# A change to a kernel

A Trainium2 kernel in raw Bass. Each change is traced through the code before it is run; then its result is given, and at the end why.

## The inputs

From the reference program:

~~~python
kernel_name = 'mk_xattn_ffn_d1_seqx_r4_9cdcb7'
~~~

The reference program's inputs, by name, type and shape:

~~~text
x: float32 [16, 128, 1024]
ctx_4096: float32 [16, 128, 1024]
L0_ffn_gate_codes: int32 [2752, 1024]
L0_ffn_gate_scales: float32 [2752, 16]
L0_ffn_up_codes: int32 [2752, 1024]
L0_ffn_up_scales: float32 [2752, 16]
L0_ffn_down_codes: int32 [1024, 2752]
L0_ffn_down_scales: float32 [1024, 43]
~~~

## The kernel

This version passes the check below. Parts that the changes do not touch are left out, as marked.

~~~python
from contextlib import ExitStack
import concourse.bass as bass
from concourse import mybir
F32 = mybir.dt.float32
F32R = mybir.dt.float32r
I32 = mybir.dt.int32
BF16 = mybir.dt.bfloat16
ALU = mybir.AluOpType
ACT = mybir.ActivationFunctionType
AX = mybir.AxisListType
P = 128
HEADS = 8
BLOCK = 64
EPS = 1e-5
WIDE = 512
XS = 2
LR = 4
LINES = [(0.30380716919898987, 1.1266502141952515), (0.1301555633544922, 0.12570476531982422),
         (0.09966795146465302, 0.014562471769750118), (0.09105003625154495, 0.0),
         (0.08134990185499191, -0.0017696022987365723), (0.09180294722318649, -0.02929653413593769),
         (0.12190717458724976, -0.16882604360580444), (0.2770431637763977, -1.2163453102111816)]
CENTRE = 7.0
class Turn:
    def __init__(self, p, k):
        self.n = p * XS + k
        self.slot = k % XS
        self.round = p + k // XS
class Steps:
    def __init__(self, sem):
        self.sem, self.base, self.local = sem, 0, 0
    def mark(self, ins):
        ins.then_inc(self.sem, 1)
        self.local += 1
        return self.base + self.local
    def enter(self, p, per, first=0):
        start = self.base + self.local - first * per
        self.base, self.local, self.start, self.per = p * per + start, 0, start, per
    def leave(self, end):
        assert self.local == self.per, (self.local, self.per)
        self.base, self.local = self.start + end * self.per, 0
def wait(eng, sem, value):
    if not (isinstance(value, int) and value <= 0):
        eng.wait_ge(sem, value)
def xattn_ffn(nc, x, ctx, gu_codes, gu_scales, d_codes, d_scales, out):
    B, C, N = x.shape
    T = B * C
    GU = gu_codes.shape[0]
    KT = d_codes.shape[0]
    HT = N // P
    TB = T // WIDE
    TT = T // P
    HALF = P // 2
    QT = WIDE // P
    FULL = KT - 1
    ITEM = HT * P
    assert C == P and ITEM == N and GU == 2 * FULL + 1 and N == 2 * WIDE and T == TB * WIDE
    assert B % XS == 0 and FULL % 2 == 1 and TB == 4
    NI = GU + KT
    x1_dram = nc.dram_tensor("x1_scratch", (B, P, N), F32).ap()
    wd_dram = nc.dram_tensor("wd_scratch", (KT, P, N), F32).ap()
    inter_dram = nc.dram_tensor("inter_scratch", (TT, P, KT, P), F32).ap()
    with ExitStack() as st:
        def sb(name, shape, dt):
            return st.enter_context(nc.sbuf_tensor(name, shape, dt))
        def sem(name):
            return st.enter_context(nc.semaphore(name))
        R1 = sb("R1", [P, 2 * HT * T], F32R)
        R2 = sb("R2", [P, 8 * ITEM], F32R)
        F = sb("F", [P, 15 * N], F32)
# ... lines 70 to 74 left out
        bn = sb("bn", [P, 2, 6], F32)
        bn2 = sb("bn2", [P, 2, 6], F32)
        mv = sb("mv", [P, 2], F32)
        mv2 = sb("mv2", [P, 2], F32)
        veps = sb("veps", [P, 1], F32)
        veps2 = sb("veps2", [P, 1], F32)
        rstd = sb("rstd", [P, 1], F32)
        rstd2 = sb("rstd2", [P, 1], F32)
        nmr = sb("nmr", [P, 1], F32)
        nmr2 = sb("nmr2", [P, 1], F32)
# ... lines 85 to 89 left out
        banks = [st.enter_context(nc.psum_tensor(f"bank{i}", [P, 2, WIDE], F32)) for i in range(4)]
        xh = R1[:, 0:HT * T].rearrange("p (t n) -> p t n", t=HT)
        xl = R1[:, HT * T:2 * HT * T].rearrange("p (t n) -> p t n", t=HT)
        wgu = R2[:, :].rearrange("p (s q g n) -> p s q g n", s=2, q=2, g=2)
        def f(i, n=1):
            return F[:, i * N:(i + n) * N]
# ... lines 96 to 103 left out
        xs, cs = [f(13), f(0)], [f(14), f(1)]
        x1 = [f(2), f(3)]
        expq, expk, expkT, ctxT, softq, x2, rdenw = [f(4 + i) for i in range(7)]
        pT1, pT2, pT3 = [banks[i][:, :, :].rearrange("p a n -> p (a n)") for i in range(3)]
        pDen = banks[3][:, 0, 0:HT * HEADS]
        pKV = banks[3][:, 1, 0:P]
        HW = KT * WIDE
        IT = KT * P
        wdh = R1[:, 0:HW].rearrange("p (k n) -> p k n", k=KT)
        wdl = R1[:, HW:2 * HW].rearrange("p (k n) -> p k n", k=KT)
        ih = [R1[:, 2 * HW:2 * HW + IT], R1[:, 2 * HW + 2 * IT:2 * HW + 3 * IT]]
        il = [R1[:, 2 * HW + IT:2 * HW + 2 * IT], R2[:, 0:IT]]
        it = [R2[:, IT:2 * IT].bitcast(F32), F[:, 17 * WIDE:17 * WIDE + IT]]
        FS = 17
        stage = [F[:, k * WIDE:(k + 1) * WIDE] for k in range(FS)] + \
                [R2[:, 2 * IT + (k - FS) * WIDE:2 * IT + (k - FS + 1) * WIDE].bitcast(F32) for k in range(FS, KT)]
        free = FS * WIDE + IT
        xo = [F[:, free + s * WIDE:free + (s + 1) * WIDE] for s in range(2)]
        yo = [F[:, free + (2 + s) * WIDE:free + (3 + s) * WIDE] for s in range(2)]
        assert 2 * HW + 3 * IT <= 2 * HT * T and 2 * IT + (KT - FS) * WIDE <= 8 * ITEM
        assert free + 4 * WIDE <= 15 * N
        GROUPS = [(0, 4), (4, 8), (8, 12), (12, FS), (FS, KT)]
        consts_ready = sem("consts_ready")
        x_in = [sem(f"x_in{s}") for s in range(XS)]
        ctx_in = [sem(f"ctx_in{s}") for s in range(XS)]
        x1_stored = [sem(f"x1_stored{s}") for s in range(XS)]
        veps_ready, rstd_ready, nmr_ready = sem("veps_ready"), sem("rstd_ready"), sem("nmr_ready")
        veps2_ready, rstd2_ready = sem("veps2_ready"), sem("rstd2_ready")
        kmax_ready, expq_ready, expk_ready = sem("kmax_ready"), sem("expq_ready"), sem("expk_ready")
        ctx_turned, ctxT_ready = sem("ctx_turned"), sem("ctxT_ready")
        expk_turned, expkT_ready = sem("expk_turned"), sem("expkT_ready")
        den_done, rden_ready, rdenw_ready = sem("den_done"), sem("rden_ready"), sem("rdenw_ready")
        rksum_ready, rden_turned = sem("rksum_ready"), sem("rden_turned")
        kv_done, kvs_ready, softq_ready = sem("kv_done"), sem("kvs_ready"), sem("softq_ready")
        attn_done, x1_ready, x2_ready = sem("attn_done"), sem("x1_ready"), sem("x2_ready")
        x2_turned, xh_ready, xl_ready = sem("x2_turned"), sem("xh_ready"), sem("xl_ready")
# ... lines 140 to 144 left out
        gate_done, up_done, silu_ready = sem("gate_done"), sem("up_done"), sem("silu_ready")
        blocks_done = sem("blocks_done")
        up_copied = sem("up_copied")
        inter_stored = [sem(f"inter_stored{s}") for s in range(2)]
        stage_in = [sem(f"stage_in{g}") for g in range(len(GROUPS))]
        wdh_ready, wdl_ready = sem("wdh_ready"), sem("wdl_ready")
        inter_in = [sem(f"inter_in{s}") for s in range(2)]
        x1_in = [sem(f"x1_in{s}") for s in range(2)]
        ih_ready, il_ready = sem("ih_ready"), sem("il_ready")
        down_step, y_ready = sem("down_step"), sem("y_ready")
        y_stored = [sem(f"y_stored{s}") for s in range(2)]
        dve_step = sem("dve_step")
        pool_step = sem("pool_step")
        NCONST = 3
        LOOPS = B // XS - 1
        PAIRS = FULL // 2
        TILES = 2 * TT
        def stages(p, k):
            i = p * XS + k
            if not isinstance(i, int):
                return Turn(p, k), Turn(p, k - 1), Turn(p, k - 2)
            return [Turn(p, k - d) if 0 <= i - d < B else None for d in range(3)]
        block = st.enter_context(nc.Block())
        @block.sync
        def _(sp):
            def load_codes(n, slot, src):
                sp.dma_start(codes[slot], src).then_inc(codes_in[slot], 16)
            def load_scales(n, slot, src):
                sp.dma_start(scales[slot], src.unsqueeze(1).to_broadcast([2, BLOCK, ITEM])).then_inc(scales_in[slot], 16)
            def at(a, i):
                return a[i] if isinstance(i, int) else a[bass.ds(i, 1)].rearrange("o p n -> (o p) n")
            def load_item(n, slot, cod, scl, i):
                wait(sp, code7_ready, n - 1)
                load_codes(n, slot, at(cod, i))
                wait(sp, w_ready, n - 1)
                load_scales(n, slot, at(scl, i))
            def load_x(t):
                sp.dma_start(xs[t.slot], at(x, t.n)).then_inc(x_in[t.slot], 16)
            def load_ctx(t):
                sp.dma_start(cs[t.slot], at(ctx, t.n)).then_inc(ctx_in[t.slot], 16)
            load_item(0, 0, gu_codes, gu_scales, 0)
            load_item(1, 1, gu_codes, gu_scales, 1)
# ... lines 187 to 190 left out
            load_ctx(Turn(0, 1))
            def mixer_turn(p, k, load):
                b, new = Turn(p, k - 1), Turn(p, k + 1)
                if load:
                    sp.wait_ge(ctx_turned, b.n + 1)
                    sp.wait_ge(expk_ready, b.n + 1)
                    load_ctx(new)
                sp.wait_ge(x1_ready, b.n + 1)
                if load:
                    load_x(new)
                sp.dma_start(at(x1_dram, b.n), x1[b.slot]).then_inc(x1_stored[b.slot], 16)
            mixer_turn(0, 1, True)
            with sp.Fori(0, LOOPS - 1) as p:
                for k in range(2, 2 + XS):
                    mixer_turn(p, k, True)
            for k in range(2, 2 + XS + 1):
                mixer_turn(LOOPS - 1, k, k == 2)
            sp.wait_ge(xl_ready, B)
            for s in range(XS):
                sp.wait_ge(x1_stored[s], B // XS * 16)
            load_item(2, 0, d_codes, d_scales, 0)
            load_item(3, 1, gu_codes, gu_scales, 2)
            def store_block(c, tb, rows=None):
                s = tb % 2
                sp.wait_ge(blocks_done, c * TB + tb + 1 + TB)
                if rows is None:
                    dst = inter_dram[tb * QT:(tb + 1) * QT, :, bass.ds(c, 1), :].rearrange("q p o n -> p (q o) n")
                    sp.dma_start(dst, inter[s].rearrange("p (q n) -> p q n", q=QT)).then_inc(inter_stored[s], 16)
                    return
                for a in range(2):
                    dst = inter_dram[tb * QT:(tb + 1) * QT, a * HALF:(a + 1) * HALF, c, :].rearrange("q p n -> p q n")
                    sp.dma_start(dst, inter[s][0:HALF, :].rearrange("p (q n) -> p q n", q=QT)).then_inc(inter_stored[s], 16)
            def store_wd(c, par):
                sp.wait_ge(w_ready, c * 3 + 3)
                sp.dma_start(at(wd_dram, c), w[par]).then_inc(wd_stored[par], 16)
# ... lines 226 to 242 left out
            sp.wait_ge(w_ready, NI)
            sp.dma_start(wd_dram[KT - 1], w[0]).then_inc(wd_stored[0], 16)
            store_block(c, 2)
            store_block(c, 3)
            sp.wait_ge(wd_stored[0], 16 * (FULL // 2 + 2))
            sp.wait_ge(wd_stored[1], 16 * (FULL // 2))
            def load_stage(half, g):
                a, b = GROUPS[g]
                src = wd_dram[a:b, :, half * WIDE:(half + 1) * WIDE].rearrange("k p n -> p k n")
                if a < FS:
                    dst = F[:, a * WIDE:b * WIDE].rearrange("p (k n) -> p k n", n=WIDE)
                else:
                    dst = R2[:, 2 * IT:2 * IT + (b - a) * WIDE].bitcast(F32).rearrange("p (k n) -> p k n", n=WIDE)
                sp.dma_start(dst, src).then_inc(stage_in[g], 16)
            for g in range(len(GROUPS) - 1):
                load_stage(0, g)
            for tb in range(TB):
                store_block(FULL, tb, HALF)
            sp.wait_ge(gate_done, TB * KT)
            load_stage(0, len(GROUPS) - 1)
            for s in range(2):
                sp.wait_ge(inter_stored[s], 16 * (2 * FULL + 4))
            def load_tile(t, slot, half):
                g = t + half * TT
                wait(sp, il_ready, g - 1)
                dst = it[slot].rearrange("p (k n) -> p k n", k=KT)
                src = inter_dram[t] if isinstance(t, int) else \
                    inter_dram[bass.ds(t, 1)].rearrange("o p k n -> (o p) k n")
                sp.dma_start(dst, src).then_inc(inter_in[slot], 16)
            def load_x1(t, slot, half):
                sp.dma_start(xo[slot], at(x1_dram, t)[:, half * WIDE:(half + 1) * WIDE]).then_inc(x1_in[slot], 16)
            def store_y(t, slot, half):
                sp.wait_ge(y_ready, t + half * TT + 1)
                sp.dma_start(at(out, t)[:, half * WIDE:(half + 1) * WIDE], yo[slot]).then_inc(y_stored[slot], 16)
            for half in range(2):
                for t in range(2):
                    load_tile(t, t, half)
                    if half:
                        store_y(TT - 2 + t, t, half - 1)
                    load_x1(t, t, half)
                if half == 0:
                    for g in range(len(GROUPS)):
                        sp.wait_ge(wdl_ready, GROUPS[g][1])
                        load_stage(1, g)
                with sp.Fori(0, TT // 2 - 1) as q:
# ... lines 288 to 294 left out
            for s in range(2):
                sp.wait_ge(y_stored[s], 16 * TT)
        @block.gpsimd
        def _(pool):
            own = Steps(pool_step)
            m = [own.mark(nc.gpsimd.memset(a, v)) for a, v in
                 ((ident[:, :], 0.0), (headmask[:, :], 1.0), (headsel[:, :], 1.0), (halfneg[:, :], -0.5), (one[:, :], 1.0))]
            pool.wait_ge(pool_step, m[-1])
            nc.gpsimd.affine_select(out=ident[:, :], in_=ident[:, :], compare_op=ALU.not_equal, fill=1.0, base=0,
                                    pattern=[[-1, P]], channel_multiplier=1).then_inc(consts_ready, 1)
            D = P // HEADS
            for a, cols in ((headmask[:, :].rearrange("p (h d) -> p h d", h=HEADS), D), (headsel[:, :].unsqueeze(2), 1)):
                k = own.mark(nc.gpsimd.affine_select(out=a, in_=a, compare_op=ALU.is_ge, fill=0.0, base=0,
                                                     pattern=[[-D, HEADS], [0, cols]], channel_multiplier=1))
                pool.wait_ge(pool_step, k)
                nc.gpsimd.affine_select(out=a, in_=a, compare_op=ALU.is_ge, fill=0.0, base=D - 1,
                                        pattern=[[D, HEADS], [0, cols]], channel_multiplier=-1).then_inc(consts_ready, 1)
            def power(src_ready, n, dst, src, ready):
                pool.wait_ge(src_ready, n + 1)
                nc.gpsimd.tensor_tensor(dst, src, halfneg[:, :], ALU.pow).then_inc(ready, 1)
            def mixer_turn(p, k):
                a, b, _ = stages(p, k)
                if a:
                    power(veps_ready, a.n, rstd[:, :], veps[:, :], rstd_ready)
                if b:
                    power(veps2_ready, b.n, rstd2[:, :], veps2[:, :], rstd2_ready)
                if a:
                    pool.wait_ge(rden_ready, a.n + 1)
                    wait(pool, rden_turned, a.n)
                    nc.gpsimd.tensor_tensor(rdenw.rearrange("p (t d) -> p t d", d=D),
                                            rden[:, :].unsqueeze(2).to_broadcast([P, HT * HEADS, D]),
                                            one[:, :].unsqueeze(2).to_broadcast([P, HT * HEADS, D]),
                                            ALU.mult).then_inc(rdenw_ready, 1)
            mixer_turn(0, 0)
            mixer_turn(0, 1)
            with pool.Fori(0, LOOPS) as p:
                for k in range(2, 2 + XS):
                    mixer_turn(p, k)
            mixer_turn(LOOPS, 2)
            mixer_turn(LOOPS, 3)
        def lines_of(act, n, s, middle=None):
            act.wait_ge(code7_ready, n + 1)
            for q in range(8):
                if q < LR:
                    wait(act, lines_merged, (n - 1) * 6 + [4, 4, 5, 6][q])
                else:
                    act.wait_ge(lines_merged, n * 6 + [1, 1, 2, 3][q - LR])
                slope, offset = LINES[q]
                nc.scalar.activation(lines[q % LR], code7[s], ACT.Copy, bias=offset, scale=slope).then_inc(line_ready, 1)
                if q == LR - 1 and middle:
                    middle()
        @block.scalar
        def _(act):
            def hi_of(n, s, c, g, par):
                act.wait_ge(w_ready, n + 1)
                wait(act, up_done, (c - 1) * TB)
                nc.scalar.activation(wgu[:, par, 0, g], w[s], ACT.Copy).then_inc(wh_ready, 1)
            def mixer_turn(p, k):
                a, _, c = stages(p, k)
                if c:
                    act.wait_ge(x2_turned, c.n + 1)
                    dst = xh[:, :, c.n * P:(c.n + 1) * P] if isinstance(c.n, int) else xh[:, :, bass.ds(c.n * P, P)]
                    nc.scalar.copy(dst, pT2.rearrange("p (t n) -> p t n", t=HT)).then_inc(xh_ready, 1)
                if a:
                    act.wait_ge(nmr_ready, a.n + 1)
                    wait(act, softq_ready, a.n)
                    nc.scalar.activation(expq, xs[a.slot], ACT.Exp, bias=nmr[:, :], scale=rstd[:, :]).then_inc(expq_ready, 1)
                    act.wait_ge(kmax_ready, a.n + 1)
                    wait(act, expk_turned, a.n)
                    wait(act, rksum_ready, a.n)
                    nc.scalar.activation(expk, cs[a.slot], ACT.Exp, bias=nkmax[:, :], accum_out=ksum[:, :]).then_inc(expk_ready, 1)
                    act.wait_ge(ctx_turned, a.n + 1)
                    wait(act, kv_done, a.n)
                    nc.scalar.copy(ctxT, pT2).then_inc(ctxT_ready, 1)
                    act.wait_ge(expk_turned, a.n + 1)
                    nc.scalar.copy(expkT, pT1).then_inc(expkT_ready, 1)
            lines_of(act, 0, 0)
            hi_of(0, 0, 0, 0, 0)
            lines_of(act, 1, 1)
            hi_of(1, 1, 0, 1, 0)
# ... lines 375 to 381 left out
            def silu_of(c, tb):
                act.wait_ge(gate_done, c * TB + tb + 1)
                act.wait_ge(blocks_done, c * TB + tb - 1 + TB)
                nc.scalar.activation(silu[tb % 2], banks[tb][:, 0, :], ACT.Silu).then_inc(silu_ready, 1)
            def chunk_pair(p):
                for j in range(2):
                    c = p * 2 + j
                    n = p * 6 + 2 + 3 * j
                    lines_of(act, n, j)
                    silu_of(c, 0)
                    lines_of(act, n + 1, 1 - j)
                    silu_of(c, 1)
                    lines_of(act, n + 2, j, lambda: hi_of(n + 1, 1 - j, c + 1, 0, 1 - j))
                    hi_of(n + 2, j, c + 1, 1, 1 - j)
                    silu_of(c, 2)
                    silu_of(c, 3)
# ... lines 398 to 409 left out
            for tb in range(TB):
                s = tb % 2
                act.wait_ge(gate_done, FULL * TB + tb + 1)
                act.wait_ge(blocks_done, FULL * TB + tb - 1 + TB)
                nc.scalar.activation(silu[s][0:HALF, :], banks[tb][0:HALF, 0, :], ACT.Silu).then_inc(silu_ready, 1)
                act.wait_ge(inter_stored[s], 16 * (2 * FULL + 2 * (tb // 2)))
                nc.scalar.copy(inter[s][0:HALF, :], banks[tb][HALF:P, 0, :]).then_inc(up_copied, 1)
            def split_weights(half):
                for g, (a, b) in enumerate(GROUPS):
                    act.wait_ge(stage_in[g], 16 * (half + 1))
                    for k in range(a, b):
                        if half:
                            act.wait_ge(down_step, KT * (TT - 1) + k + 1)
                        nc.scalar.copy(wdh[:, k, :], stage[k]).then_inc(wdh_ready, 1)
            def split_tile(t, slot, half):
                g = t + half * TT
                act.wait_ge(inter_in[slot], 16 * (g // 2 + 1) if isinstance(g, int) else tile_round(t, half))
                wait(act, down_step, (g - 1) * KT)
                nc.scalar.copy(ih[slot], it[slot]).then_inc(ih_ready, 1)
            act.wait_ge(gate_done, TB * KT)
            for half in range(2):
                split_tile(0, 0, half)
                split_weights(half)
                split_tile(1, 1, half)
                with act.Fori(0, TT // 2 - 1) as q:
                    def tile_round(t, half):
                        return q * 16 + 16 * (half * TT // 2 + 2)
                    for s in range(2):
                        split_tile(q * 2 + 2 + s, s, half)
        @block.vector
        def _(dve):
            own = Steps(dve_step)
            def after(token):
                dve.wait_ge(dve_step, token)
            for i in range(TB):
                nc.vector.memset(bn[:, 0, i:i + 1], 0.0).then_inc(blocks_done, 1)
            def centre(n, s):
                dve.wait_ge(codes_in[s], centre_round(n))
                nc.vector.tensor_scalar(code7[s], codes[s], CENTRE, None, ALU.subtract).then_inc(code7_ready, 1)
            def centre_round(n):
                return 16 * (n // 2 + 1)
            def merge(n, s, round_, middle=None, w_free=None):
# ... lines 452 to 471 left out
                dve.wait_ge(scales_in[s], round_)
                vt.tensor_tensor(w[s], w[s], scales[s], ALU.mult).then_inc(w_ready, 1)
            def lo_of(m, s, g, par):
                dve.wait_ge(wh_ready, m + 1)
                nc.vector.tensor_tensor(wgu[:, par, 1, g], w[s], wgu[:, par, 0, g].bitcast(F32), ALU.subtract).then_inc(wl_ready, 1)
            for n in range(2):
                centre(n, n)
                merge(n, n, 16)
                dve.wait_ge(w_ready, n + 1)
                lo_of(n, n, n, 0)
            def stats(src, bn_, mv_, veps_, ready):
                for i in range(2):
                    nc.vector.bn_stats(bn_[:, i, :], src[:, i * WIDE:(i + 1) * WIDE])
                dve.drain()
                after(own.mark(nc.vector.bn_aggr(mv_[:, :], bn_[:, :, :].rearrange("p a n -> p (a n)"))))
                nc.vector.tensor_scalar(veps_[:, :], mv_[:, 1:2], EPS, None, ALU.add).then_inc(ready, 1)
            def mixer_turn(p, k):
                a, b, c = stages(p, k)
                if b:
                    dve.wait_ge(kv_done, b.n + 1)
                    dve.wait_ge(rksum_ready, b.n + 1)
                    nc.vector.scalar_tensor_tensor(kvs[:, :], pKV, rksum[:, :], headmask[:, :], ALU.mult, ALU.mult).then_inc(kvs_ready, 1)
                    dve.wait_ge(rden_turned, b.n + 1)
                    nc.vector.tensor_tensor(softq, expq, pT3, ALU.mult).then_inc(softq_ready, 1)
                if c:
                    dve.wait_ge(xh_ready, c.n + 1)
                    if isinstance(c.n, int):
                        h, l = (v[:, :, c.n * P:(c.n + 1) * P] for v in (xh, xl))
                    else:
                        h, l = (v[:, :, bass.ds(c.n * P, P)] for v in (xh, xl))
                    nc.vector.tensor_tensor(l, pT2.rearrange("p (t n) -> p t n", t=HT), h.bitcast(F32), ALU.subtract).then_inc(xl_ready, 1)
                if a:
                    dve.wait_ge(x_in[a.slot], (a.round + 1) * 16)
                    stats(xs[a.slot], bn, mv, veps, veps_ready)
                    dve.wait_ge(ctx_in[a.slot], (a.round + 1) * 16)
                    nc.vector.tensor_reduce(nkmax[:, :], cs[a.slot], AX.X, ALU.max, negate=True).then_inc(kmax_ready, 1)
                    dve.wait_ge(rstd_ready, a.n + 1)
                    nc.vector.scalar_tensor_tensor(nmr[:, :], mv[:, 0:1], -1.0, rstd[:, :], ALU.mult, ALU.mult).then_inc(nmr_ready, 1)
                if b:
                    dve.wait_ge(attn_done, b.n + 1)
                    if c:
                        dve.wait_ge(x1_stored[b.slot], b.round * 16)
                    nc.vector.tensor_tensor(x1[b.slot], xs[b.slot], pT1, ALU.add).then_inc(x1_ready, 1)
                    dve.wait_ge(x1_ready, b.n + 1)
                    stats(x1[b.slot], bn2, mv2, veps2, veps2_ready)
                if a:
                    dve.wait_ge(den_done, a.n + 1)
                    nc.vector.reciprocal(rden[:, :], pDen).then_inc(rden_ready, 1)
                    dve.wait_ge(expk_ready, a.n + 1)
                    nc.vector.reciprocal(rksum[:, :], ksum[:, :]).then_inc(rksum_ready, 1)
                if b:
                    dve.wait_ge(rstd2_ready, b.n + 1)
                    after(own.mark(nc.vector.scalar_tensor_tensor(nmr2[:, :], mv2[:, 0:1], -1.0, rstd2[:, :], ALU.mult, ALU.mult)))
                    nc.vector.tensor_scalar(x2, x1[b.slot], rstd2[:, :], nmr2[:, :], ALU.mult, ALU.add).then_inc(x2_ready, 1)
            dve.wait_ge(consts_ready, NCONST)
            mixer_turn(0, 0)
            mixer_turn(0, 1)
            with dve.Fori(0, LOOPS) as p:
                own.enter(p, XS * 3)
                for k in range(2, 2 + XS):
                    mixer_turn(p, k)
            own.leave(LOOPS)
            mixer_turn(LOOPS, 2)
            mixer_turn(LOOPS, 3)
            def block_out(c, tb):
                dve.wait_ge(silu_ready, c * TB + tb + 1)
                dve.wait_ge(up_done, c * TB + tb + 1)
                wait(dve, inter_stored[tb % 2], c * 32 + 16 * (tb // 2))
                nc.vector.tensor_tensor(inter[tb % 2], silu[tb % 2], banks[tb][:, 1, :], ALU.mult).then_inc(blocks_done, 1)
            centre(2, 0)
            def chunk_pair(p):
                for j in range(2):
                    c = p * 2 + j
                    n = p * 6 + 2 + 3 * j
                    def centre_in(k, s):
                        dve.wait_ge(codes_in[s], p * 48 + 16 * (k // 2 + 1))
                        nc.vector.tensor_scalar(code7[s], codes[s], CENTRE, None, ALU.subtract).then_inc(code7_ready, 1)
                    def round_in(k):
                        return p * 48 + 16 * (k // 2 + 1)
# ... lines 551 to 555 left out
                    def middle():
                        dve.wait_ge(w_ready, n + 2)
                        lo_of(c * 2 + 2, 1 - j, 0, 1 - j)
                        centre_in(k + 3, 1 - j)
# ... lines 560 to 570 left out
            def centre_last(n, s):
                dve.wait_ge(codes_in[s], 16 * (n // 2 + 1))
                nc.vector.tensor_scalar(code7[s], codes[s], CENTRE, None, ALU.subtract).then_inc(code7_ready, 1)
            merge(NI - 3, 0, 16 * ((NI - 3) // 2 + 1), lambda: centre_last(NI - 2, 1))
            block_out(c, 0)
# ... lines 576 to 582 left out
            for tb in range(TB):
                s = tb % 2
                dve.wait_ge(silu_ready, FULL * TB + tb + 1)
                dve.wait_ge(up_copied, tb + 1)
                nc.vector.tensor_tensor(inter[s][0:HALF, :], inter[s][0:HALF, :], silu[s][0:HALF, :], ALU.mult).then_inc(blocks_done, 1)
            def split_weights():
                for k in range(KT):
                    dve.wait_ge(wdh_ready, half * KT + k + 1)
                    nc.vector.tensor_tensor(wdl[:, k, :], stage[k], wdh[:, k, :].bitcast(F32), ALU.subtract).then_inc(wdl_ready, 1)
            def split_tile(g, slot):
                dve.wait_ge(ih_ready, g + 1)
                h = ih[slot].bitcast(F32)
                nc.vector.tensor_tensor(il[slot][:, 0:FULL * P], it[slot][:, 0:FULL * P], h[:, 0:FULL * P], ALU.subtract)
                nc.vector.tensor_tensor(ih[slot][HALF:P, FULL * P:], it[slot][HALF:P, FULL * P:], h[HALF:P, FULL * P:],
                                        ALU.subtract).then_inc(il_ready, 1)
            def tile_out(g, slot, uses):
                dve.wait_ge(down_step, (g + 1) * KT)
                dve.wait_ge(x1_in[slot], uses)
                wait(dve, y_stored[slot], uses - 16)
                nc.vector.tensor_tensor(yo[slot], xo[slot], banks[slot][:, 0, :], ALU.add).then_inc(y_ready, 1)
            for s in range(2):
                dve.wait_ge(inter_stored[s], 16 * (2 * FULL + 4))
            for half in range(2):
                g0 = half * TT
                split_tile(g0, 0)
                if half:
                    tile_out(g0 - 1, 1, 16 * (TT // 2))
                split_weights()
                split_tile(g0 + 1, 1)
                tile_out(g0, 0, 16 * (half * TT // 2 + 1))
                split_tile(g0 + 2, 0)
# ... lines 614 to 623 left out
        def _(pe):
            def turn_tiles(dst, src):
                for t in range(HT):
                    i = pe.transpose(dst[:, t * P:(t + 1) * P], src[:, t * P:(t + 1) * P], ident[:, :])
                return i
            def mixer_turn(p, k):
                a, b, c = stages(p, k)
                if b:
                    pe.wait_ge(rdenw_ready, b.n + 1)
                    turn_tiles(pT3, rdenw).then_inc(rden_turned, 1)
                    pe.wait_ge(ctxT_ready, b.n + 1)
                    pe.wait_ge(expkT_ready, b.n + 1)
                    for t in range(HT):
                        i = pe.matmul(pKV, expkT[:, t * P:(t + 1) * P], ctxT[:, t * P:(t + 1) * P],
                                      start=(t == 0), stop=(t == HT - 1))
                    i.then_inc(kv_done, 1)
                if a:
                    pe.wait_ge(ctx_in[a.slot], (a.round + 1) * 16)
                    if c:
                        pe.wait_ge(xl_ready, c.n + 1)
                    turn_tiles(pT2, cs[a.slot]).then_inc(ctx_turned, 1)
                if b:
                    pe.wait_ge(kvs_ready, b.n + 1)
                    pe.wait_ge(softq_ready, b.n + 1)
                    for h in range(2):
                        i = pe.matmul(pT1[:, h * WIDE:(h + 1) * WIDE], kvs[:, :], softq[:, h * WIDE:(h + 1) * WIDE],
                                      start=True, stop=True)
                    i.then_inc(attn_done, 1)
                if a:
                    pe.wait_ge(expq_ready, a.n + 1)
                    wait(pe, rden_ready, a.n)
                    for t in range(HT):
                        i = pe.matmul(pDen[:, t * HEADS:(t + 1) * HEADS], expq[:, t * P:(t + 1) * P], headsel[:, :],
                                      start=True, stop=True)
                    i.then_inc(den_done, 1)
                    pe.wait_ge(expk_ready, a.n + 1)
                    if b:
                        pe.wait_ge(x1_ready, b.n + 1)
                    turn_tiles(pT1, expk).then_inc(expk_turned, 1)
                if b:
                    pe.wait_ge(x2_ready, b.n + 1)
                    if a:
                        pe.wait_ge(ctxT_ready, a.n + 1)
                    turn_tiles(pT2, x2).then_inc(x2_turned, 1)
            pe.wait_ge(consts_ready, NCONST)
            mixer_turn(0, 0)
# ... lines 670 to 674 left out
            mixer_turn(LOOPS, 3)
            def products(dst, par, g, tb):
                for t in range(HT):
                    hi, lo = (wgu[:, par, q, g, t * P:(t + 1) * P] for q in range(2))
                    cols = slice(tb * WIDE, (tb + 1) * WIDE)
                    pe.matmul(dst, hi, xh[:, t, cols], start=(t == 0), stop=False)
                    pe.matmul(dst, hi, xl[:, t, cols], start=False, stop=False)
                    i = pe.matmul(dst, lo, xh[:, t, cols], start=False, stop=(t == HT - 1))
                return i
            def chunk(c, par):
                for tb in range(TB):
                    pe.wait_ge(blocks_done, c * TB + tb + 1)
                    if tb == 0:
                        pe.wait_ge(wl_ready, c * 2 + 1)
                    products(banks[tb][:, 0, :], par, 0, tb).then_inc(gate_done, 1)
                    if tb == 0:
                        pe.wait_ge(wl_ready, c * 2 + 2)
                    products(banks[tb][:, 1, :], par, 1, tb).then_inc(up_done, 1)
# ... lines 693 to 697 left out
            for tb in range(TB):
                pe.wait_ge(blocks_done, FULL * TB + tb + 1)
                pe.wait_ge(wl_ready, GU)
                products(banks[tb][:, 0, :], 1, 0, tb).then_inc(gate_done, 1)
            def tile(g, slot, half, first=False):
                pe.wait_ge(il_ready, g + 1)
                wait(pe, y_ready, g - 1)
                dst = banks[slot][:, 0, :]
                for k in range(KT):
                    if first:
                        pe.wait_ge(wdl_ready, half * KT + k + 1)
                    h, l = (v[slot][:, k * P:(k + 1) * P] for v in (ih, il))
                    if k < FULL:
                        pe.matmul(dst, h, wdh[:, k, :], start=(k == 0), stop=False)
                        pe.matmul(dst, h, wdl[:, k, :], start=False, stop=False)
                        i = pe.matmul(dst, l, wdh[:, k, :], start=False, stop=False)
                    else:
                        pe.matmul(dst, h, wdh[:, k, :], start=False, stop=False)
                        i = pe.matmul(dst, h, wdl[:, k, :], start=False, stop=True)
                    i.then_inc(down_step, 1)
            pe.wait_ge(blocks_done, (KT + 1) * TB)
            for half in range(2):
                g0 = half * TT
                for t in range(2):
                    tile(g0 + t, t, half, t == 0)
                with pe.Fori(0, TT // 2 - 1) as q:
                    for s in range(2):
                        tile(q * 2 + (g0 + 2 + s), s, half)
def kernel(x, ctx_4096, L0_ffn_gate_codes, L0_ffn_gate_scales, L0_ffn_up_codes, L0_ffn_up_scales,
# ... lines 727 to 731 left out
    I, H = L0_ffn_gate_codes.shape
    full, half = I // P, I % P
    def turned(codes, scales, a, b):
        c = np.asarray(codes)[a:b].T.reshape(H // P, P, b - a).transpose(1, 0, 2)
        s = np.asarray(scales)[a:b].T.reshape(H // P, 2, b - a).transpose(1, 0, 2)
        return c, s
# ... lines 738 to 747 left out
    dc, ds = np.asarray(L0_ffn_down_codes).T, np.asarray(L0_ffn_down_scales).T
# ... lines 749 to 754 left out
    for name, a in arrays.items():
        ins[f"in_{name}"] = np.ascontiguousarray(a)
        args.append(nc.dram_tensor(f"in_{name}", a.shape, mybir.dt.from_np(a.dtype), kind="ExternalInput").ap())
    out = nc.dram_tensor("out_y", x.shape, F32, kind="ExternalOutput").ap()
# ... lines 759 to 762 left out
~~~

## The check

Each version is built for the chip and then run in the instruction-level simulator with its race detector on. The run must end, and the outputs must be finite and agree with the reference within bounds. A version can fail by a data race, a semaphore race, a deadlock, NaN or inf, wrong values, a read of memory that it has not written, or a refusal by the build. The simulator fills memory that was never written with NaN and refuses most reads of bytes that still belong to an earlier tile.

## Change 1, to the kernel above

~~~diff
--- before.py
+++ after.py
@@ -111,24 +111,24 @@
         IT = KT * P
         wdh = R1[:, 0:HW].rearrange("p (k n) -> p k n", k=KT)
         wdl = R1[:, HW:2 * HW].rearrange("p (k n) -> p k n", k=KT)
-        ih = [R1[:, 2 * HW:2 * HW + IT], R1[:, 2 * HW + 2 * IT:2 * HW + 3 * IT]]
-        il = [R1[:, 2 * HW + IT:2 * HW + 2 * IT], R2[:, 0:IT]]
-        it = [R2[:, IT:2 * IT].bitcast(F32), F[:, 17 * WIDE:17 * WIDE + IT]]
-        FS = 17
+        ih = [R2[:, 0:IT], R1[:, 2 * HW:2 * HW + IT]]
+        il = [R1[:, 2 * HW + IT:2 * HW + 2 * IT], R1[:, 2 * HW + 2 * IT:2 * HW + 3 * IT]]
+        FS = 15
         stage = [F[:, k * WIDE:(k + 1) * WIDE] for k in range(FS)] + \
-                [R2[:, 2 * IT + (k - FS) * WIDE:2 * IT + (k - FS + 1) * WIDE].bitcast(F32) for k in range(FS, KT)]
-        free = FS * WIDE + IT
+                [R2[:, IT + (k - FS) * WIDE:IT + (k - FS + 1) * WIDE].bitcast(F32) for k in range(FS, KT)]
+        it = [F[:, FS * WIDE + s * IT:FS * WIDE + (s + 1) * IT] for s in range(2)]
+        free = FS * WIDE + 2 * IT
         xo = [F[:, free + s * WIDE:free + (s + 1) * WIDE] for s in range(2)]
         yo = [F[:, free + (2 + s) * WIDE:free + (3 + s) * WIDE] for s in range(2)]
-        assert 2 * HW + 3 * IT <= 2 * HT * T and 2 * IT + (KT - FS) * WIDE <= 8 * ITEM
-        assert free + 4 * WIDE <= 15 * N
+        assert 2 * HW + 3 * IT <= 2 * HT * T and IT + (KT - FS) * WIDE <= 8 * ITEM
+        assert free >= 13 * N and free + 4 * WIDE <= 15 * N and IT <= 4 * ITEM
         GROUPS = [(0, 4), (4, 8), (8, 12), (12, FS), (FS, KT)]
         consts_ready = sem("consts_ready")
         x_in = [sem(f"x_in{s}") for s in range(XS)]
         ctx_in = [sem(f"ctx_in{s}") for s in range(XS)]
         x1_stored = [sem(f"x1_stored{s}") for s in range(XS)]
         veps_ready, rstd_ready, nmr_ready = sem("veps_ready"), sem("rstd_ready"), sem("nmr_ready")
-        veps2_ready, rstd2_ready = sem("veps2_ready"), sem("rstd2_ready")
+        veps2_ready, rstd2_ready, nmr2_ready = sem("veps2_ready"), sem("rstd2_ready"), sem("nmr2_ready")
         kmax_ready, expq_ready, expk_ready = sem("kmax_ready"), sem("expq_ready"), sem("expk_ready")
         ctx_turned, ctxT_ready = sem("ctx_turned"), sem("ctxT_ready")
         expk_turned, expkT_ready = sem("expk_turned"), sem("expkT_ready")
@@ -149,8 +149,10 @@
         stage_in = [sem(f"stage_in{g}") for g in range(len(GROUPS))]
         wdh_ready, wdl_ready = sem("wdh_ready"), sem("wdl_ready")
         inter_in = [sem(f"inter_in{s}") for s in range(2)]
+        last_in = [sem(f"last_in{s}") for s in range(2)]
         x1_in = [sem(f"x1_in{s}") for s in range(2)]
         ih_ready, il_ready = sem("ih_ready"), sem("il_ready")
+        ih_first, il_first = sem("ih_first"), sem("il_first")
         down_step, y_ready = sem("down_step"), sem("y_ready")
         y_stored = [sem(f"y_stored{s}") for s in range(2)]
         dve_step = sem("dve_step")
@@ -164,6 +166,8 @@
             if not isinstance(i, int):
                 return Turn(p, k), Turn(p, k - 1), Turn(p, k - 2)
             return [Turn(p, k - d) if 0 <= i - d < B else None for d in range(3)]
+        def tokens_of(v, t):
+            return v[:, :, t.n * P:(t.n + 1) * P] if isinstance(t.n, int) else v[:, :, bass.ds(t.n * P, P)]
         block = st.enter_context(nc.Block())
         @block.sync
         def _(sp):
@@ -191,6 +195,9 @@
             load_ctx(Turn(0, 1))
             def mixer_turn(p, k, load):
                 b, new = Turn(p, k - 1), Turn(p, k + 1)
+                if stages(p, k)[2]:
+                    c = Turn(p, k - 2)
+                    sp.wait_ge(x1_stored[c.slot], (c.round + 1) * 16)
                 if load:
                     sp.wait_ge(ctx_turned, b.n + 1)
                     sp.wait_ge(expk_ready, b.n + 1)
@@ -252,23 +259,30 @@
                 if a < FS:
                     dst = F[:, a * WIDE:b * WIDE].rearrange("p (k n) -> p k n", n=WIDE)
                 else:
-                    dst = R2[:, 2 * IT:2 * IT + (b - a) * WIDE].bitcast(F32).rearrange("p (k n) -> p k n", n=WIDE)
+                    dst = R2[:, IT:IT + (b - a) * WIDE].bitcast(F32).rearrange("p (k n) -> p k n", n=WIDE)
                 sp.dma_start(dst, src).then_inc(stage_in[g], 16)
+            def load_tile(t, slot, half, cols=(0, KT)):
+                g = t + half * TT
+                wait(sp, il_ready, g - 1)
+                a, b = cols
+                dst = it[slot][:, a * P:b * P].rearrange("p (k n) -> p k n", n=P)
+                src = inter_dram[t] if isinstance(t, int) else \
+                    inter_dram[bass.ds(t, 1)].rearrange("o p k n -> (o p) k n")
+                sp.dma_start(dst, src[:, a:b, :]).then_inc(inter_in[slot], 16)
+            for s in range(2):
+                sp.wait_ge(inter_stored[s], 16 * 2 * FULL)
+            load_tile(0, 0, 0, (0, FULL))
             for g in range(len(GROUPS) - 1):
                 load_stage(0, g)
+            load_tile(1, 1, 0, (0, FULL))
             for tb in range(TB):
                 store_block(FULL, tb, HALF)
             sp.wait_ge(gate_done, TB * KT)
             load_stage(0, len(GROUPS) - 1)
             for s in range(2):
                 sp.wait_ge(inter_stored[s], 16 * (2 * FULL + 4))
-            def load_tile(t, slot, half):
-                g = t + half * TT
-                wait(sp, il_ready, g - 1)
-                dst = it[slot].rearrange("p (k n) -> p k n", k=KT)
-                src = inter_dram[t] if isinstance(t, int) else \
-                    inter_dram[bass.ds(t, 1)].rearrange("o p k n -> (o p) k n")
-                sp.dma_start(dst, src).then_inc(inter_in[slot], 16)
+            for t in range(2):
+                sp.dma_start(it[t][:, FULL * P:], inter_dram[t, :, FULL, :]).then_inc(last_in[t], 16)
             def load_x1(t, slot, half):
                 sp.dma_start(xo[slot], at(x1_dram, t)[:, half * WIDE:(half + 1) * WIDE]).then_inc(x1_in[slot], 16)
             def store_y(t, slot, half):
@@ -276,7 +290,8 @@
                 sp.dma_start(at(out, t)[:, half * WIDE:(half + 1) * WIDE], yo[slot]).then_inc(y_stored[slot], 16)
             for half in range(2):
                 for t in range(2):
-                    load_tile(t, t, half)
+                    if half:
+                        load_tile(t, t, half)
                     if half:
                         store_y(TT - 2 + t, t, half - 1)
                     load_x1(t, t, half)
@@ -350,11 +365,10 @@
                 wait(act, up_done, (c - 1) * TB)
                 nc.scalar.activation(wgu[:, par, 0, g], w[s], ACT.Copy).then_inc(wh_ready, 1)
             def mixer_turn(p, k):
-                a, _, c = stages(p, k)
+                a, b, c = stages(p, k)
                 if c:
                     act.wait_ge(x2_turned, c.n + 1)
-                    dst = xh[:, :, c.n * P:(c.n + 1) * P] if isinstance(c.n, int) else xh[:, :, bass.ds(c.n * P, P)]
-                    nc.scalar.copy(dst, pT2.rearrange("p (t n) -> p t n", t=HT)).then_inc(xh_ready, 1)
+                    nc.scalar.copy(tokens_of(xh, c), pT2.rearrange("p (t n) -> p t n", t=HT)).then_inc(xh_ready, 1)
                 if a:
                     act.wait_ge(nmr_ready, a.n + 1)
                     wait(act, softq_ready, a.n)
@@ -368,6 +382,11 @@
                     nc.scalar.copy(ctxT, pT2).then_inc(ctxT_ready, 1)
                     act.wait_ge(expk_turned, a.n + 1)
                     nc.scalar.copy(expkT, pT1).then_inc(expkT_ready, 1)
+                if b:
+                    act.wait_ge(nmr2_ready, b.n + 1)
+                    if c:
+                        act.wait_ge(x2_turned, c.n + 1)
+                    nc.scalar.activation(x2, x1[b.slot], ACT.Identity, bias=nmr2[:, :], scale=rstd2[:, :]).then_inc(x2_ready, 1)
             lines_of(act, 0, 0)
             hi_of(0, 0, 0, 0, 0)
             lines_of(act, 1, 1)
@@ -421,21 +440,28 @@
                         if half:
                             act.wait_ge(down_step, KT * (TT - 1) + k + 1)
                         nc.scalar.copy(wdh[:, k, :], stage[k]).then_inc(wdh_ready, 1)
-            def split_tile(t, slot, half):
-                g = t + half * TT
-                act.wait_ge(inter_in[slot], 16 * (g // 2 + 1) if isinstance(g, int) else tile_round(t, half))
+            def split_tile(g, slot, uses):
+                act.wait_ge(inter_in[slot], uses)
                 wait(act, down_step, (g - 1) * KT)
                 nc.scalar.copy(ih[slot], it[slot]).then_inc(ih_ready, 1)
+            act.wait_ge(inter_in[0], 16)
+            act.wait_ge(up_done, FULL * TB)
+            nc.scalar.copy(ih[0][:, 0:FULL * P], it[0][:, 0:FULL * P]).then_inc(ih_first, 1)
             act.wait_ge(gate_done, TB * KT)
+            split_weights(0)
+            act.wait_ge(last_in[0], 16)
+            nc.scalar.copy(ih[0][:, FULL * P:], it[0][:, FULL * P:]).then_inc(ih_ready, 1)
+            act.wait_ge(last_in[1], 16)
+            split_tile(1, 1, 16)
             for half in range(2):
-                split_tile(0, 0, half)
-                split_weights(half)
-                split_tile(1, 1, half)
+                g0, u0 = half * TT, 16 * half * TT // 2
+                if half:
+                    split_tile(g0, 0, u0 + 16)
+                    split_weights(half)
+                    split_tile(g0 + 1, 1, u0 + 16)
                 with act.Fori(0, TT // 2 - 1) as q:
-                    def tile_round(t, half):
-                        return q * 16 + 16 * (half * TT // 2 + 2)
                     for s in range(2):
-                        split_tile(q * 2 + 2 + s, s, half)
+                        split_tile(q * 2 + (g0 + 2 + s), s, q * 16 + (u0 + 32))
         @block.vector
         def _(dve):
             own = Steps(dve_step)
@@ -487,30 +513,28 @@
                 nc.vector.tensor_scalar(veps_[:, :], mv_[:, 1:2], EPS, None, ALU.add).then_inc(ready, 1)
             def mixer_turn(p, k):
                 a, b, c = stages(p, k)
+                if a:
+                    dve.wait_ge(x_in[a.slot], (a.round + 1) * 16)
+                    stats(xs[a.slot], bn, mv, veps, veps_ready)
                 if b:
                     dve.wait_ge(kv_done, b.n + 1)
                     dve.wait_ge(rksum_ready, b.n + 1)
                     nc.vector.scalar_tensor_tensor(kvs[:, :], pKV, rksum[:, :], headmask[:, :], ALU.mult, ALU.mult).then_inc(kvs_ready, 1)
+                if a:
+                    dve.wait_ge(rstd_ready, a.n + 1)
+                    nc.vector.scalar_tensor_tensor(nmr[:, :], mv[:, 0:1], -1.0, rstd[:, :], ALU.mult, ALU.mult).then_inc(nmr_ready, 1)
+                if b:
                     dve.wait_ge(rden_turned, b.n + 1)
                     nc.vector.tensor_tensor(softq, expq, pT3, ALU.mult).then_inc(softq_ready, 1)
                 if c:
                     dve.wait_ge(xh_ready, c.n + 1)
-                    if isinstance(c.n, int):
-                        h, l = (v[:, :, c.n * P:(c.n + 1) * P] for v in (xh, xl))
-                    else:
-                        h, l = (v[:, :, bass.ds(c.n * P, P)] for v in (xh, xl))
+                    h, l = (tokens_of(v, c) for v in (xh, xl))
                     nc.vector.tensor_tensor(l, pT2.rearrange("p (t n) -> p t n", t=HT), h.bitcast(F32), ALU.subtract).then_inc(xl_ready, 1)
                 if a:
-                    dve.wait_ge(x_in[a.slot], (a.round + 1) * 16)
-                    stats(xs[a.slot], bn, mv, veps, veps_ready)
                     dve.wait_ge(ctx_in[a.slot], (a.round + 1) * 16)
                     nc.vector.tensor_reduce(nkmax[:, :], cs[a.slot], AX.X, ALU.max, negate=True).then_inc(kmax_ready, 1)
-                    dve.wait_ge(rstd_ready, a.n + 1)
-                    nc.vector.scalar_tensor_tensor(nmr[:, :], mv[:, 0:1], -1.0, rstd[:, :], ALU.mult, ALU.mult).then_inc(nmr_ready, 1)
                 if b:
                     dve.wait_ge(attn_done, b.n + 1)
-                    if c:
-                        dve.wait_ge(x1_stored[b.slot], b.round * 16)
                     nc.vector.tensor_tensor(x1[b.slot], xs[b.slot], pT1, ALU.add).then_inc(x1_ready, 1)
                     dve.wait_ge(x1_ready, b.n + 1)
                     stats(x1[b.slot], bn2, mv2, veps2, veps2_ready)
@@ -521,13 +545,12 @@
                     nc.vector.reciprocal(rksum[:, :], ksum[:, :]).then_inc(rksum_ready, 1)
                 if b:
                     dve.wait_ge(rstd2_ready, b.n + 1)
-                    after(own.mark(nc.vector.scalar_tensor_tensor(nmr2[:, :], mv2[:, 0:1], -1.0, rstd2[:, :], ALU.mult, ALU.mult)))
-                    nc.vector.tensor_scalar(x2, x1[b.slot], rstd2[:, :], nmr2[:, :], ALU.mult, ALU.add).then_inc(x2_ready, 1)
+                    nc.vector.scalar_tensor_tensor(nmr2[:, :], mv2[:, 0:1], -1.0, rstd2[:, :], ALU.mult, ALU.mult).then_inc(nmr2_ready, 1)
             dve.wait_ge(consts_ready, NCONST)
             mixer_turn(0, 0)
             mixer_turn(0, 1)
             with dve.Fori(0, LOOPS) as p:
-                own.enter(p, XS * 3)
+                own.enter(p, XS * 2)
                 for k in range(2, 2 + XS):
                     mixer_turn(p, k)
             own.leave(LOOPS)
@@ -585,16 +608,21 @@
                 dve.wait_ge(silu_ready, FULL * TB + tb + 1)
                 dve.wait_ge(up_copied, tb + 1)
                 nc.vector.tensor_tensor(inter[s][0:HALF, :], inter[s][0:HALF, :], silu[s][0:HALF, :], ALU.mult).then_inc(blocks_done, 1)
-            def split_weights():
+            def split_weights(half):
                 for k in range(KT):
                     dve.wait_ge(wdh_ready, half * KT + k + 1)
                     nc.vector.tensor_tensor(wdl[:, k, :], stage[k], wdh[:, k, :].bitcast(F32), ALU.subtract).then_inc(wdl_ready, 1)
+            def lo_full(slot):
+                h = ih[slot].bitcast(F32)
+                return nc.vector.tensor_tensor(il[slot][:, 0:FULL * P], it[slot][:, 0:FULL * P], h[:, 0:FULL * P], ALU.subtract)
+            def lo_last(slot):
+                h = ih[slot].bitcast(F32)
+                nc.vector.tensor_tensor(ih[slot][HALF:P, FULL * P:], it[slot][HALF:P, FULL * P:], h[HALF:P, FULL * P:],
+                                        ALU.subtract).then_inc(il_ready, 1)
             def split_tile(g, slot):
                 dve.wait_ge(ih_ready, g + 1)
-                h = ih[slot].bitcast(F32)
-                nc.vector.tensor_tensor(il[slot][:, 0:FULL * P], it[slot][:, 0:FULL * P], h[:, 0:FULL * P], ALU.subtract)
-                nc.vector.tensor_tensor(ih[slot][HALF:P, FULL * P:], it[slot][HALF:P, FULL * P:], h[HALF:P, FULL * P:],
-                                        ALU.subtract).then_inc(il_ready, 1)
+                lo_full(slot)
+                lo_last(slot)
             def tile_out(g, slot, uses):
                 dve.wait_ge(down_step, (g + 1) * KT)
                 dve.wait_ge(x1_in[slot], uses)
@@ -604,10 +632,16 @@
                 dve.wait_ge(inter_stored[s], 16 * (2 * FULL + 4))
             for half in range(2):
                 g0 = half * TT
-                split_tile(g0, 0)
                 if half:
+                    split_tile(g0, 0)
+                    split_weights(half)
                     tile_out(g0 - 1, 1, 16 * (TT // 2))
-                split_weights()
+                else:
+                    split_weights(half)
+                    dve.wait_ge(ih_first, 1)
+                    lo_full(0).then_inc(il_first, 1)
+                    dve.wait_ge(ih_ready, 1)
+                    lo_last(0)
                 split_tile(g0 + 1, 1)
                 tile_out(g0, 0, 16 * (half * TT // 2 + 1))
                 split_tile(g0 + 2, 0)
@@ -629,20 +663,14 @@
             def mixer_turn(p, k):
                 a, b, c = stages(p, k)
                 if b:
-                    pe.wait_ge(rdenw_ready, b.n + 1)
-                    turn_tiles(pT3, rdenw).then_inc(rden_turned, 1)
                     pe.wait_ge(ctxT_ready, b.n + 1)
                     pe.wait_ge(expkT_ready, b.n + 1)
                     for t in range(HT):
                         i = pe.matmul(pKV, expkT[:, t * P:(t + 1) * P], ctxT[:, t * P:(t + 1) * P],
                                       start=(t == 0), stop=(t == HT - 1))
                     i.then_inc(kv_done, 1)
-                if a:
-                    pe.wait_ge(ctx_in[a.slot], (a.round + 1) * 16)
-                    if c:
-                        pe.wait_ge(xl_ready, c.n + 1)
-                    turn_tiles(pT2, cs[a.slot]).then_inc(ctx_turned, 1)
-                if b:
+                    pe.wait_ge(rdenw_ready, b.n + 1)
+                    turn_tiles(pT3, rdenw).then_inc(rden_turned, 1)
                     pe.wait_ge(kvs_ready, b.n + 1)
                     pe.wait_ge(softq_ready, b.n + 1)
                     for h in range(2):
@@ -656,6 +684,10 @@
                         i = pe.matmul(pDen[:, t * HEADS:(t + 1) * HEADS], expq[:, t * P:(t + 1) * P], headsel[:, :],
                                       start=True, stop=True)
                     i.then_inc(den_done, 1)
+                    pe.wait_ge(ctx_in[a.slot], (a.round + 1) * 16)
+                    if c:
+                        pe.wait_ge(xl_ready, c.n + 1)
+                    turn_tiles(pT2, cs[a.slot]).then_inc(ctx_turned, 1)
                     pe.wait_ge(expk_ready, a.n + 1)
                     if b:
                         pe.wait_ge(x1_ready, b.n + 1)
@@ -716,10 +748,24 @@
                         i = pe.matmul(dst, h, wdl[:, k, :], start=False, stop=True)
                     i.then_inc(down_step, 1)
             pe.wait_ge(blocks_done, (KT + 1) * TB)
+            pe.wait_ge(ih_first, 1)
+            dst, h, l = banks[0][:, 0, :], ih[0], il[0]
+            for k in range(FULL):
+                pe.wait_ge(wdl_ready, k + 1)
+                pe.matmul(dst, h[:, k * P:(k + 1) * P], wdh[:, k, :], start=(k == 0), stop=False)
+                pe.matmul(dst, h[:, k * P:(k + 1) * P], wdl[:, k, :], start=False, stop=False)
+            pe.wait_ge(il_first, 1)
+            for k in range(FULL):
+                pe.matmul(dst, l[:, k * P:(k + 1) * P], wdh[:, k, :], start=False, stop=False).then_inc(down_step, 1)
+            pe.wait_ge(wdl_ready, KT)
+            pe.wait_ge(il_ready, 1)
+            pe.matmul(dst, h[:, FULL * P:], wdh[:, FULL, :], start=False, stop=False)
+            pe.matmul(dst, h[:, FULL * P:], wdl[:, FULL, :], start=False, stop=True).then_inc(down_step, 1)
             for half in range(2):
                 g0 = half * TT
-                for t in range(2):
-                    tile(g0 + t, t, half, t == 0)
+                if half:
+                    tile(g0, 0, half, True)
+                tile(g0 + 1, 1, half)
                 with pe.Fori(0, TT // 2 - 1) as q:
                     for s in range(2):
                         tile(q * 2 + (g0 + 2 + s), s, half)
~~~

### Trace

1. The hunks, in order.
- Phase-two layout: `ih[0]` moves to `R2[:, 0:IT]`, FS goes 17→15, the R2 stages start at IT, and both `it` slots sit in F. `nmr2_ready`, `last_in`, `ih_first` and `il_first` are new. `tokens_of` is a helper.
- sync, mixer: a new wait on `x1_stored[c.slot]`.
- sync, down: `load_tile` takes columns; tiles 0 and 1 load in two parts.
- scalar, mixer: x2 is now an Identity activation.
- scalar, down: the first tile's high part is split in two.
- vector, mixer: stats and nmr move earlier, the `x1_stored` wait goes, and x2 leaves. `own.enter` becomes XS*2.
- vector, down: `lo_full` and `lo_last`; `split_weights(half)` moves.
- tensor, mixer: the rdenw and ctx transposes move. Down: tile 0 is written out by hand.

2. Space. The group bounds and the half tile point to KT = 22, which the printed lines do not fix; FULL = 21 then gives IT = 2816. `free` = 7680 + 5632 = 13312 = 13*1024, and 13312 + 2048 = 15360 = 15*N, so both asserts hold exactly. R2: 2816 + 7*512 = 6400 ≤ 8192. `ih[0]` ends at 2816 ≤ 4096, inside parity 0 of `wgu`. The layout fits.

3. Is `ih[0]` written while `wgu` parity 0 is still read? The scalar line `act.wait_ge(up_done, FULL * TB)` covers chunk 20, the last even chunk, and the final gate uses `products(..., 1, 0, tb)`, parity 1. R2 stages reach past 4096, but their load follows `sp.wait_ge(gate_done, TB * KT)`. Closed. What else lies in F between 8.5N and 13N is partly left out, so nothing is decided from it.

4. Counts for the split tile. `inter_stored` 16*2*FULL is two stores per slot per chunk over 21 chunks, and only columns 0..FULL are read then. The last column follows `16 * (2 * FULL + 4)` through `last_in`. `inter_in[0]` is 16 for tile 0 and 32 for tile 2, and the scalar loop at q=0 waits `u0+32` = 32. PE's hand-written tile 0 gives 21 + 1 = 22 `down_step` increments, which matches KT. `il_ready` gets one from `lo_last(0)`. These agree.

5. Can the down phase lock? Scalar: `ih_first`, then all weights, then the tile's last part. Vector: weights, `ih_first`, `lo_full`, `ih_ready`, `lo_last`. PE: `ih_first`, `wdl_ready`, `il_first`, `il_ready`. The orders agree. In half 1 the vector engine does the weights before `tile_out(g0 - 1)`; PE's tile 16 needs `y_ready` 15, already given by tile 14, and tile 17 needs 16, given after the weights. No cycle.

6. Mixer turn k, with a=k, b=k-1, c=k-2. Vector: stats(a), kvs(b), nmr(a), softq(b), xl(c), kmax(a), x1(b), stats(b), rden(a), rksum(a), nmr2(b). PE: kv(b), rden turned(b), attn(b), den(a), ctx(a), expk(a), x2(b). Scalar: xh(c), expq(a), expk(a), ctxT(a), expkT(a), x2(b). Each producer precedes its consumer: den(a) needs expq(a), which needs nmr(a) and softq(b); both come before `attn_done` on the vector engine. x2(b) needs only nmr2(b), which needs rstd2(b). No deadlock appears.

7. Does rstd(a) now overwrite a value that expq(b) still reads? Stats(a) runs before the wait on kv. The previous vector turn waited `den_done`, and PE issues that only after `expq_ready` of that same turn. So expq(b) has completed. nmr(a) follows `kv_done(b)`, which PE gives after `expkT_ready(b)`, later on the scalar engine than expq(b). Both close.

8. Are rstd2, nmr2 and x2 safe with scalar reading them? The next veps2 and nmr2 follow `attn_done` of the next turn; PE reaches that after its `x2_ready` wait of this turn. x2 is rewritten after `x2_turned(c)`. Closed. The two `own.mark` calls left per turn are the two stats (a and b), so XS*2 matches the loop. pT2 for ctx(a) waits `xl_ready(c)`, and x2 over pT2 waits `ctxT_ready(a)`. Closed.

9. Who now orders vector's write to `x1[b.slot]` against the DMA that stores its former contents? The removed lines were `if c: dve.wait_ge(x1_stored[b.slot], b.round * 16)`. At turn k the write is for k-1, and the slot was last stored for k-3. The replacement is indirect: sync's turn j waits `x1_stored` for j-2... with `c = Turn(p, k - 2)`, then issues `load_x` for j+1, and vector's stats at turn j+1 wait for that load. With j = k-1 the wait covers k-3. So every vector turn that has an `a` from a loaded x is ordered.

10. The last turns. P=128, WIDE=512 and TB=4 give T=2048, B=16, LOOPS=7. Sync runs turn 1, the loop p=0..5 gives turns 2..13, then `mixer_turn(LOOPS - 1, k, k == 2)` gives 14 (load), 15 and 16 (no load). Turn 14 waits for store 12, loads x for 15, then issues store 13. Vector turn 15 waits for x 15 and writes x1 for 14 over slot 0, last stored for 12: ordered.

11. Vector turn 16 is `mixer_turn(LOOPS, 2)`: `stages` gives a=None, b=15, c=14. It has no `x_in` wait. It writes `x1[1]` for 15, whose slot held 13. Store 13 was issued in sync's turn 14 after `load_x(15)`, so x 15's arrival says nothing of it. Sync's turn 15 does wait for store 13, but load is False, so it only issues store 14, which no other engine waits on. Vector's remaining waits at turn 16 are kv_done, rksum_ready, rden_turned, xh_ready and attn_done, and the engines behind them wait on no `x1_stored`. The next `x1_stored` waits, after the mixer, are sync's own.

12. Does x1_ready or queue order help? No: store 13 reads the bytes asynchronously, and the Trainium skill's DMA page gives the completion semaphore as the ordering a kernel author has. So the DMA read of `f(3)` for turn 13 and the vector write for 15 have no happens-before path. The old wait had b.round = 7, thus 112, which is exactly seven stores (1, 3, ..., 13); it was the only line for this turn.

13. Weighing. The rest traced closes. The missing order at turn 16 holds on every schedule as an absence of ordering, though in time the store probably ends long before, so values would likely be right. With the race detector on, the forecast is a data race on `x1[1]` between the store to `x1_dram` and the vector add.

Verdict before the run: it fails with a data race (chance of passing: 13 in 100).

### Result

The version failed with a data race.

~~~text
RaceCondition: Single-core race (core 0)
WRITE(F) without proper synchronization with prior op READ(F) that updates x1_stored1 to 112, but this WRITE only waited on x1_stored1 >= 96. The prior op is SDMA packets on HWDGE queue of SP (qSPDynamicHW) engines 0,1,2,3,4,5,6,7,8,9,10,11,12,13,14,15 (#49 on engine 0).
Prior Instruction I-124 :  SP DMACopy out=[dt.float32@x1_scratch_set+1703936:[[1024, 128], [1, 1024]]] in=[dt.float32@F_set+3072:[[15360, 128], [1, 1024]]] queue=qSPDynamicHW mode=Copy oob_is_err=True cce_op=AluOpType.bypass single_packet=False ant_dge_precooked=True  update:S[x1_stored1]+=16
Current Instruction I-1588 : DVE TensorTensor wait:S[attn_done]>=16 out=[dt.float32@F_set+3072:[[15360, 128], [1, 1024]]] in=[dt.float32@F_set:[[15360, 128], [1, 1024]], dt.float32@bank0_set:[[1024, 128], [1, 1024]]] op=AluOpType.add  update:S[x1_ready]++1
~~~

## Trying a fix

Step 11 found this fault. I-124 is store 13, whose completion takes `x1_stored1` to 112. I-1588, waiting for `attn_done` 16, is turn 16's add into `x1[1]`. Only 96 was known there, so that turn needs the removed wait back.

~~~diff
--- before.py
+++ after.py
@@ -536,4 +536,6 @@
                 if b:
                     dve.wait_ge(attn_done, b.n + 1)
+                    if not a:
+                        dve.wait_ge(x1_stored[b.slot], b.round * 16)
                     nc.vector.tensor_tensor(x1[b.slot], xs[b.slot], pT1, ALU.add).then_inc(x1_ready, 1)
                     dve.wait_ge(x1_ready, b.n + 1)
~~~

Only turn 16 has `b` without `a`; there `b.round * 16` is 112, the completion of store 13. Store 15 follows `x1_ready` 16, so its increment comes after the wait. Store 13 depends only on earlier turns, so no cycle arises. Turns with `a` keep their order through `x_in`. The remaining risk is a hidden fault in the down phase, likely where `it[1]` shares F with buffers defined in left-out lines. Chance of passing: 85 in 100.

The patched version passed the check.

The pass confirms that the restored wait orders turn 16's add after the store, and it clears the doubt about `it[1]` sharing F, a guess at left-out lines, for the simulator; the patched version was not run on a chip. The patch cures the fault. Only turn 16 has `b` without `a`, so the change gives up one removed wait there and keeps the rest.

## Why change 1 failed

The deciding rule is the Trainium skill's on DMA: the completion semaphore is the ordering an author has. Before the change the vector engine waited on it directly in each turn with b and c, the last included. A chip has the same unordered read and write; corruption there is possible; that the timing makes it unlikely is inferred, not run.

The trace in hindsight. The forecast was right. Step 11 decided it, with step 10's turn count and step 12's 112.

Step 2 is false in "which the printed lines do not fix": with FS = 15, WIDE = 512 and N = 1024, the new asserts require 7680 + 256*KT ≥ 13312 and 7680 + 256*KT + 2048 ≤ 15360, so KT is exactly 22. Its later sums stand.

Step 3 left the rest of F between 8.5N and 13N open because its lines are left out. The patched version's pass settles that doubt for the simulator.

Step 6's "x2(b) needs only nmr2(b)" leaves out the wait on `x2_turned` for c, which the same scalar turn has already met before xh(c). Step 11's "The next `x1_stored` waits, after the mixer" skips sync turn 16, still in the mixer, which waits for store 14 (128 on `x1_stored[0]`). That wait is also sync's own, so the conclusion stands. Step 11's list of the vector engine's remaining waits at turn 16 is complete only up to the add: `x1_ready` and `rstd2_ready` follow it in that turn, too late to order it.

To carry over. When a DMA-completion wait is moved from the writer to a queue that passes it on through a later load, check the drain turns where that load no longer happens and the write still does.
